# A change to a kernel

A Trainium2 kernel in raw Bass. Each change is traced through the code before it is run; then its result is given, and at the end why.

## The inputs

From the reference program:

~~~python
kernel_name = 'mk_adj_ffn_d1_adj_256_64fb1c'
~~~

The reference program's inputs, by name, type and shape:

~~~text
x: float32 [8, 2048, 256]
adj: int32 [8, 2048, 2048]
L0_gnn_W: float32 [512, 256]
L0_gnn_b: float32 [256]
L0_ffn_W_fx: float32 [512, 256]
L0_ffn_b_fx: float32 [512]
L0_ffn_W_x: float32 [512, 256]
L0_ffn_b_x: float32 [512]
L0_ffn_W_slice: float32 [64, 64]
L0_ffn_b_slice: float32 [64]
L0_ffn_temperature: float32 [1, 8, 1, 1]
L0_ffn_hy_in_w: float32 [1168, 512]
L0_ffn_hy_conv_w: float32 [640, 3]
L0_ffn_hy_conv_b: float32 [640]
L0_ffn_hy_dt_bias: float32 [8]
L0_ffn_hy_A_log: float32 [8]
L0_ffn_hy_D: float32 [8]
L0_ffn_hy_fcD_w: float32 [8, 512]
L0_ffn_hy_norm_w: float32 [512]
L0_ffn_hy_out_w: float32 [512, 512]
L0_ffn_out_w: float32 [256, 512]
L0_ffn_out_b: float32 [256]
~~~

## The kernel

This version passes the check below. Parts that the changes do not touch are left out, as marked.

~~~python
from contextlib import ExitStack
import concourse.bass as bass
from concourse import mybir
F32 = mybir.dt.float32
BF16 = mybir.dt.bfloat16
I32 = mybir.dt.int32
U32 = mybir.dt.uint32
ALU = mybir.AluOpType
ACT = mybir.ActivationFunctionType
AX_X = mybir.AxisListType.X
P = 128
B, N, C = 8, 2048, 256
H, HP, G = 8, 64, 64
DI = H * HP
NS = 64
# ... lines 16 to 21 stand in the diff
NSEG = N // SEG
CAND = S + 1
TOP = 32
ROWS = N + 1
LN_EPS = 1e-5
BIG = 3.0e38
TOTAL = B * TILES
MIX_PAIRS = 5
LAG = TILES + 2 * MIX_PAIRS
# ... lines 31 to 33 left out
def adj_ffn(nc, x, adj, gnn_w, gnn_b, wfx_t, b_fx, w_x, b_x, wslice_t, b_slice, temperature,
            in_w_t, conv_w, conv_b, dt_bias, a_log, d_skip, fcd_t, norm_w, hyout_t, out_w_t, out_b, out):
# ... lines 36 to 38 left out
    tables = [nc.dram_tensor(f"normed_table{j}", (ROWS, C), F32, kind="Internal").ap() for j in range(2)]
    x2_rows = nc.dram_tensor("x2_rows", (B * N, C), F32, kind="Internal").ap()
    turned = nc.dram_tensor("turned_weights", (B * N, DI), F32, kind="Internal").ap()
    with ExitStack() as ctx:
        def sb(name, shape, dt=F32):
            return ctx.enter_context(nc.sbuf_tensor("sb_" + name, shape, dt))
        def sem(name):
            return ctx.enter_context(nc.semaphore(name))
        bank = [ctx.enter_context(nc.psum_tensor(f"bank{i}", [P, 512], F32)) for i in range(8)]
        ident = sb("ident", [P, P])
        ones = sb("ones", [P, P])
# ... lines 50 to 56 left out
        shift = sb("shift", [G, K3, P])
# ... lines 58 to 61 left out
        bias_rows = sb("bias_rows", [P, CONV])
        blog, convb = bias_rows[0:1, 0:DI], bias_rows[32:33, :]
        wg_b, bout = bias_rows[64:65, 0:C], bias_rows[64:65, C:2 * C]
        wfx = sb("wfx", [P, 2, DI])
        bfx = sb("bfx", [G, DI])
        wlog = sb("wlog", [P, 2, DI])
        rtemp = sb("rtemp", [P, H])
        slice_pair = sb("slice_pair", [P, P])
        b_slice2 = sb("b_slice2", [1, P])
# ... lines 71 to 77 stand in the diff
        fcd = sb("fcd", [P, 4, H])
        normw = sb("normw", [P, 4])
        w_hyout = sb("w_hyout", [P, 4, DI])
        w_out = sb("w_out", [P, 4, C])
        adj_t = sb("adj_t", [P, N], I32)
# ... lines 83 to 87 left out
        cand_bit = sb("cand_bit", [P, CAND, SEG], I32)
        cand = sb("cand", [P, CAND, SEG])
# ... lines 90 to 97 stand in the diff
        h_t = sb("h_t", [P, 4, P])
        x2 = sb("x2", [P, 2, C])
# ... lines 100 to 110 left out
        expo = sb("expo", [P, DI])
        sw = sb("sw", [P, DI])
        swt_out = sb("swt_out", [P, 2, DI])
        sw_cur = sb("sw_cur", [P, 2, DI])
        out_t = sb("out_t", [P, 2, C])
        ln_x = sb("ln_x", [P, 2, C])
# ... lines 117 to 129 stand in the diff
        dt_v = sb("dt_v", [G, G])
# ... lines 131 to 149 stand in the diff
        first_x = gathered[:, 0, 0:TILES * C].rearrange("p (m c) -> p m c", m=TILES)
        first_stats = gathered[:, 1, 0:TILES * 6].rearrange("p (m c) -> p m c", m=TILES)
        first_mv = gathered[:, 1, TILES * 6:TILES * 8].rearrange("p (m c) -> p m c", m=TILES)
        first_rstd = gathered[:, 1, TILES * 8:TILES * 9]
        gathered_flat = gathered[:, :, :].rearrange("p s c -> p (s c)")
        last_sw = gathered_flat[:, 0:TILES * DI].rearrange("p (m c) -> p m c", m=TILES)
        last_x2 = gathered_flat[:, TILES * DI:TILES * (DI + C)].rearrange("p (m c) -> p m c", m=TILES)
        last_landed = [sem(f"last_landed{k}") for k in range(TILES // CHUNK)]
        last_stored = sem("last_stored")
        first_x_landed = [sem(f"first_x_landed{k}") for k in range(TILES // CHUNK)]
# ... lines 160 to 165 left out
        x_landed = [sem(f"x_landed{s}") for s in range(2)]
        xn_landed = [sem(f"xn_landed{s}") for s in range(2)]
# ... lines 168 to 173 stand in the diff
        slices_landed = sem("slices_landed")
        first_var_ready = sem("first_var_ready")
# ... lines 176 to 182 left out
        a_log_capped = sem("a_log_capped")
        neg_a_ready = sem("neg_a_ready")
# ... lines 185 to 190 stand in the diff
        h_psum = sem("h_psum")
        h_ready = sem("h_ready")
# ... lines 193 to 206 left out
        exp_ready = sem("exp_ready")
# ... lines 208 to 214 left out
        slices_psum = sem("slices_psum")
# ... lines 216 to 221 left out
        scanned = sem("scanned")
        xs_copied = sem("xs_copied")
# ... lines 224 to 229 stand in the diff
        conv_psum = sem("conv_psum")
        conv_exp = sem("conv_exp")
# ... lines 232 to 242 left out
        ot_psum = sem("ot_psum")
# ... lines 244 to 250 stand in the diff
            return not isinstance(m, int) or 0 <= m < TOTAL
        def pairs(eng, b, start, pair, *flags):
            if start < PAIRS - 3:
                with eng.Fori(start, PAIRS - 2) as i:
# ... lines 255 to 257 left out
            pair(b, PAIRS - 2, 2, *flags)
            pair(b, PAIRS - 1, 0, *flags)
        def over_batches(eng, pair):
# ... lines 261 to 269 left out
            for i in range(PAIRS):
# ... lines 271 to 296 left out
        def _(sp):
# ... lines 298 to 303 left out
            for j in range(2):
                sp.dma_start(tables[j][N:ROWS, :], zeros[:, :]).then_inc(zero_rows_stored, 16)
# ... lines 306 to 310 left out
            for k in range(TILES // CHUNK):
                rows = slice(k * CHUNK * P, (k + 1) * CHUNK * P)
                sp.wait_ge(first_normed, k + 1)
                sp.dma_start(tables[0][rows, :].rearrange("(m p) c -> p m c", p=P), first_x[:, k * CHUNK:(k + 1) * CHUNK, :]
# ... lines 315 to 319 left out
            sp.dma_start(rtemp[:, :], temperature.partition_broadcast(P)).then_inc(slices_landed, 16)
# ... lines 321 to 324 left out
            for dst, src in (
# ... lines 326 to 328 left out
                (bfx[:, :], b_fx.partition_broadcast(G)),
# ... lines 330 to 336 stand in the diff
                (neg_a[0:H, :], a_log),
                (neg_a[32:32 + H, :], a_log),
                (dskip[:, :], d_skip),
                (fcd[:, :, :], fcd_t.rearrange(chunks, p=P)),
# ... lines 341 to 346 left out
                sp.dma_start(dst, src).then_inc(weights_landed, 16)
# ... lines 348 to 353 stand in the diff
                sp.dma_start(sw_cur[:, s, :], turned[bass.ds(m * P, P), :]).then_inc(swcur_landed[s], 16)
# ... lines 355 to 360 left out
            def pair(b, i, prepare, finish, own):
                p = b * PAIRS + i
                for s in range(2):
                    n = 2 * p + s
                    sp.wait_ge(xn_free, n + 1)
                    sp.wait_ge(table_stored[s], 16 * (p + 2))
                    sp.dma_start(xn_t[:, s, :], tables[own][bass.ds((2 * i + s) * P, P), :]).then_inc(xn_landed[s], 16)
                    ending = to_finish(n, p, s) if finish else []
                    for j, (m, slot, q) in enumerate(ending):
                        if j >= 2:
                            store_finished(m - 2, slot)
                        load_to_finish(m, slot, q + 1)
                    if exists(n + 1):
# ... lines 374 to 379 stand in the diff
                                     ).then_inc(lnx_landed[slot], 16)
                    for slot, q in to_normalise(p, s, prepare):
                        row = (2 * i + s if prepare == 1 else 2 * (i + s) + slot) * P
                        sp.wait_ge(normed_ready, 2 * q + slot + 1)
                        sp.dma_start(tables[1 - own][bass.ds(row, P), :], ln_out[:, slot, :]
                                     ).then_inc(table_stored[slot], 16)
                    sp.wait_ge(x2_ready, n + 1)
                    sp.dma_start(x2_rows[bass.ds(n * P, P), :], x2[:, s, :]).then_inc(x2_stored[s], 16)
                    for m, slot, q in ending[-2:]:
                        store_finished(m, slot)
                    if exists(n + 6):
# ... lines 391 to 397 left out
            for k in range(TILES // CHUNK):
                rows = slice((TOTAL - TILES + k * CHUNK) * P, (TOTAL - TILES + (k + 1) * CHUNK) * P)
# ... lines 400 to 407 left out
            sp.wait_ge(last_stored, 16 * PAIRS)
            for s in range(2):
                sp.wait_ge(out_stored[s], 16 * ((TOTAL - TILES) // 2 + 1))
                sp.wait_ge(table_stored[s], 16 * (TOTAL // 2 + 1))
            sp.wait_ge(zero_rows_stored, 32)
        @block.gpsimd
        def _(pool):
            steps = [0]
            def stepped(ins):
                steps[0] += 1
                ins.then_inc(const_step, 1)
            def wait_steps():
                pool.wait_ge(const_step, steps[0])
            stepped(pool.memset(ident[:, :], 0.0))
            stepped(pool.memset(shift[:, :, :], 0.0))
            stepped(pool.memset(head_sel[:, :, :], 0.0))
            stepped(pool.memset(head_of_row[:, :], 0.0))
            stepped(pool.memset(ones[:, :], 1.0))
            stepped(pool.memset(ones_col[:, :], 1.0))
            stepped(pool.memset(eps_col[:, :], LN_EPS))
            stepped(pool.memset(dt_blocks[:, :], 0.0))
            stepped(pool.memset(ot_pair[:, :, :], 0.0))
# ... lines 430 to 435 stand in the diff
            for e in range(SEG):
                stepped(pool.memset(bit_mask[:, e:e + 1], 1 << (SEG - 1 - e)))
            wait_steps()
            def diagonal(view, base, pattern, fill=1.0):
                stepped(pool.affine_select(out=view, in_=view, compare_op=ALU.not_equal, fill=fill, base=base,
                                           pattern=pattern, channel_multiplier=1))
            diagonal(ident[:, :], 0, [[-1, P]])
            for e in range(SEG):
                diagonal(pack[:, e, :], 0, [[-1, P]], fill=float(1 << (SEG - 1 - e)))
            for k in range(K3):
# ... lines 446 to 453 left out
            for h in range(H):
                stepped(pool.tensor_tensor(delta[:, h, :], ident[:, 0:G], ident[:, G:P], ALU.add))
# ... lines 456 to 458 left out
            pool.wait_ge(first_table_stored, 16 * TILES // CHUNK)
            def pair(b, i, prepare, finish, own):
                p = b * PAIRS + i
                for s in range(2):
                    n = 2 * p + s
                    pool.wait_ge(table_stored[0], 16 * (PAIRS * (b + 1) + 1))
                    pool.wait_ge(table_stored[1], 16 * (PAIRS * (b + 1) + 1))
# ... lines 466 to 472 stand in the diff
                        ).then_inc(rows_gathered[s], 16)
            over_batches_by_table(pool, pair)
        @block.vector
        def _(v):
            def make_keys(m):
                v.wait_ge(bits_psum, m + 1)
                v.scalar_tensor_tensor(out=keys[:, :], in0=bank[7][:, C:2 * C], scalar=0.0, in1=seg_base[:, :],
                                       op0=ALU.is_gt, op1=ALU.mult)
                v.drain()
                v.tensor_tensor(keys[:, :], keys[:, :], bank[7][:, C:2 * C], ALU.add).then_inc(keys_ready, 1)
# ... lines 483 to 493 left out
            by_column = (first, cand[:, :, :].rearrange("p s e -> p (s e)"),
                         [min(8 * (r + 1), CAND) * SEG for r in range(TOP // 8)])
            def unpack_segments():
# ... lines 497 to 500 left out
                v.tensor_tensor(cand_bit[:, :, :], top_int[:, 0:CAND].unsqueeze(2).to_broadcast([P, CAND, SEG]),
                                bit_mask[:, :].unsqueeze(1).to_broadcast([P, CAND, SEG]), ALU.bitwise_and)
                v.drain()
                v.tensor_tensor(cand[:, :, :], top_base[:, 0:CAND].unsqueeze(2).to_broadcast([P, CAND, SEG]),
                                bit_index[:, :].unsqueeze(1).to_broadcast([P, CAND, SEG]), ALU.subtract)
                v.drain()
                v.scalar_tensor_tensor(out=cand[:, :, :].rearrange("p s e -> p (s e)"),
                                       in0=cand_bit[:, :, :].rearrange("p s e -> p (s e)"), scalar=0.0,
# ... lines 509 to 516 stand in the diff
            v.memset(slice_pair[:, :], 0.0)
            v.memset(w_dt[:, :, :], 0.0)
# ... lines 519 to 528 left out
            for s in range(2):
                v.sem_inc(table_stored[s], 16)
                v.sem_inc(table_stored[s], 16 * PAIRS)
                v.sem_inc(lnx_landed[s], 16 * PAIRS)
# ... lines 533 to 535 left out
            v.sem_inc(normed_ready, TILES)
# ... lines 537 to 575 left out
            v.wait_ge(weights_landed, 16 * N_WEIGHTS)
# ... lines 577 to 584 left out
            def finish_tile(m, s, q):
# ... lines 586 to 588 left out
                v.tensor_tensor(out_t[:, s, :], x2_back[:, s, :], bank[7][:, 0:C], ALU.add).then_inc(out_ready, 1)
            def head_maxima(m):
                v.wait_ge(logits_psum, m + 1)
                v.tensor_reduce(head_neg[:, :], bank[5][:, :].rearrange("p (h g) -> p h g", h=H), AX_X, ALU.max,
                                negate=True).then_inc(max_ready, 1)
            def slice_weights(m):
                v.wait_ge(exp_ready, m + 1)
                v.reciprocal(head_rec[:, :], head_sum[:, :])
                v.drain()
                v.tensor_tensor(sw[:, :].rearrange("p (h g) -> p h g", h=H),
                                expo[:, :].rearrange("p (h g) -> p h g", h=H),
                                head_rec[:, :].unsqueeze(2).to_broadcast([P, H, G]), ALU.mult
                                ).then_inc(sw_ready, 1)
            def add_norm(m, s):
                v.wait_ge(swt_kept, m + 3)
                v.tensor_tensor(norm_sum[:, :], norm_sum[:, :], norm_part[:, s, :], ALU.add).then_inc(norm_used, 1)
            def pair(b, i, prepare, finish, mixing):
# ... lines 606 to 618 stand in the diff
                    if exists(n - 2):
                        add_norm(n - 2, s)
                    if mixing:
                        mix_steps(b, i, s, 0)
                    if exists(n - 1):
                        head_maxima(n - 1)
                    if exists(n + 4):
                        make_keys(n + 4)
                    if exists(n + 2):
                        maximum_floor(s)
                    if exists(n + 4):
                        top32(by_segment, by_column)
                    elif exists(n + 3):
# ... lines 632 to 634 left out
                    if exists(n - 1):
# ... lines 636 to 639 left out
                    v.scalar_tensor_tensor(out=x2[:, s, :], in0=bank[4][:, 0:C], scalar=0.0, in1=x_t[:, s, :],
                                           op0=ALU.max, op1=ALU.add).then_inc(x2_ready, 1)
                    v.drain()
# ... lines 643 to 648 stand in the diff
                        mix_steps(b, i, s, 2)
            def copy_sums(done):
# ... lines 651 to 655 left out
                v.tensor_copy(tok_sum[:, 1, :], bank[1][:, :]).then_inc(sums_copied, 1)
            def slice_tokens(done):
                by_head = "p (h c) -> p h c"
                v.wait_ge(slices_psum, done)
                v.tensor_scalar(den[:, :], bank[6][0:G, 0:H], 1e-5, None, ALU.add)
                v.tensor_tensor(u[:, :].rearrange(by_head, h=H), bfx[:, :].rearrange(by_head, h=H),
                                bank[6][0:G, 0:H].unsqueeze(2).to_broadcast([G, H, HP]), ALU.mult)
                v.drain()
                v.reciprocal(rden[:, :], den[:, :])
                v.tensor_tensor(u[:, :], u[:, :], bank[2][0:G, :], ALU.add)
                v.drain()
                v.tensor_tensor(u[:, :].rearrange(by_head, h=H), u[:, :].rearrange(by_head, h=H),
# ... lines 668 to 677 stand in the diff
                v.scalar_tensor_tensor(out=dt_v[:, :], in0=dt_y[:, :], scalar=0.0, in1=dt_l[:, :],
                                       op0=ALU.max, op1=ALU.add)
                v.tensor_scalar(z_e, z_e, 1.0, None, ALU.add)
# ... lines 681 to 683 left out
                v.tensor_scalar(log_decay[:, :], dt_v[:, :], neg_a[:, 0:1], None, ALU.mult)
                v.drain()
                v.memset(log_decay[:, 0:1], -1e30).then_inc(log_decay_ready, 1)
                v.reciprocal(z_e, z_e)
                v.drain()
                v.tensor_tensor(z_r, z_r, z_e, ALU.mult)
            def conv_silu(done):
                v.wait_ge(conv_exp, done)
                for part, conv in ((slice(DI, CONV), bank[6][:, 0:2 * NS]), (slice(0, DI), prod)):
                    v.tensor_scalar(xbc[:, part], xbc[:, part], 1.0, None, ALU.add)
                    v.drain()
                    v.reciprocal(xbc[:, part], xbc[:, part])
                    v.drain()
                    last = v.tensor_tensor(xbc[:, part], xbc[:, part], conv, ALU.mult)
                    if part.start == DI:
                        last.then_inc(xbc_ready, 1)
                v.drain()
            def scan_decays(done):
                v.wait_ge(spread_psum, done)
                v.tensor_tensor_scan(prod, bank[2][:, :], delta[:, :, :].rearrange("p h t -> p (h t)"),
                                     0.0, ALU.mult, ALU.add).then_inc(scanned, 1)
            def mixing_weights(done):
                prod3 = prod.rearrange("p (h t) -> p h t", h=H)
                dt_col = bank[6][:, 256:256 + H]
                v.wait_ge(gram_psum, done)
                v.tensor_copy(gram[0:G, :], bank[6][0:G, 264:264 + G])
                v.tensor_copy(gram[G:P, :], bank[6][G:P, 264 + G:264 + P])
                v.drain()
                v.tensor_tensor(prod3, prod3, gram[:, :].unsqueeze(1).to_broadcast([P, H, G]), ALU.mult)
                v.drain()
                v.tensor_tensor(w_mix[0:G, :, 1:G], prod3[0:G, :, 0:G - 1],
                                dt_col[0:G].unsqueeze(2).to_broadcast([G, H, G - 1]), ALU.mult)
                v.tensor_tensor(w_mix[G:P, :, 0:G - 1], prod3[G:P, :, G - 2::-1],
                                dt_col[G:P].unsqueeze(2).to_broadcast([G, H, G - 1]), ALU.mult
                                ).then_inc(wmix_ready, 1)
            def gate(done):
                v.wait_ge(y_psum, done)
                v.tensor_tensor(y1[:, :].rearrange("p (h c) -> p h c", h=H),
                                xbc[0:G, 0:DI].rearrange("p (h c) -> p h c", h=H),
                                bank[6][0:G, 400:400 + H].unsqueeze(2).to_broadcast([G, H, HP]), ALU.mult)
                v.drain()
                v.tensor_tensor(y1[:, :], y1[:, :], bank[2][0:G, :], ALU.add)
                v.drain()
                v.tensor_tensor(yg, y1[:, :], z_r, ALU.mult)
                v.drain()
                v.tensor_tensor_reduce(out=ysq, in0=yg, in1=yg, scale=1.0, scalar=0.0,
                                       op0=ALU.mult, op1=ALU.add, accum_out=ss[:, :]).then_inc(ss_ready, 1)
            def divide_by_root(done):
                v.wait_ge(rs_ready, done)
                v.tensor_scalar(yg, yg, rs[:, 1:2], None, ALU.mult).then_inc(yg_ready, 1)
# ... lines 734 to 744 left out
                     (5, 0): (conv_silu,), (5, 2): (scan_decays,), (6, 1): (mixing_weights,), (7, 0): (gate,),
                     (7, 1): (divide_by_root,), (8, 1): (pair_outputs,), (9, 2): (keep_mix,)}
# ... lines 747 to 752 stand in the diff
            add_norm(TOTAL - 2, 0)
# ... lines 754 to 759 left out
            for j in range(TILES):
                if j % CHUNK == 0:
                    v.wait_ge(last_landed[j // CHUNK], 32)
                v.wait_ge(final_psum, TOTAL - TILES + j + 3)
                v.tensor_tensor(last_x2[:, j, :], last_x2[:, j, :], bank[LAST_BANKS[j % 4]][:, 0:C], ALU.add
                                ).then_inc(out_ready, 1)
        @block.scalar
        def _(act):
# ... lines 768 to 777 left out
            def normalise1(m, s, q):
                act.wait_ge(table_stored[s], 16 * (q + 1))
# ... lines 780 to 803 left out
            def exponentials(m):
# ... lines 805 to 809 left out
                last.then_inc(exp_ready, 1)
# ... lines 811 to 831 left out
            def pair(b, i, prepare, finish, mixing):
                p = b * PAIRS + i
                for s in range(2):
# ... lines 835 to 842 left out
                    if exists(n + 5):
                        make_mask(n + 5)
                    for slot, q in to_normalise(p, s, prepare):
                        normalise1(2 * q + slot, slot, q)
                    if mixing:
                        mix_steps(b, i, s, 1)
                    if exists(n - 1):
# ... lines 850 to 857 left out
            def copy_sums(done):
# ... lines 859 to 864 stand in the diff
            def softplus(done):
# ... lines 866 to 871 left out
                nc.scalar.activation(z_e, bank[2][0:G, :], ACT.Exp, scale=-1.0)
                nc.scalar.activation(z_r, bank[2][0:G, :], ACT.Copy).then_inc(z_used, 1)
# ... lines 874 to 881 left out
            def conv_exps(done):
                act.wait_ge(conv_psum, done)
                nc.scalar.activation(xbc[:, 0:DI], bank[2][:, :], ACT.Exp, scale=-1.0)
                nc.scalar.activation(xbc[:, DI:CONV], bank[6][:, 0:2 * NS], ACT.Exp, scale=-1.0)
                nc.scalar.activation(prod, bank[2][:, :], ACT.Copy).then_inc(conv_exp, 1)
            def copy_bc(done):
                act.wait_ge(spread_psum, done)
                nc.scalar.activation(bc_t, bank[6][0:G, 0:2 * P], ACT.Copy).then_inc(spread_copied, 1)
# ... lines 890 to 915 left out
            for at in sorted(steps):
                if keep_mix in steps[at]:
                    act.wait_ge(final_psum, TOTAL - TILES + 2)
# ... lines 919 to 921 left out
        def _(pe):
            mm = nc.tensor.matmul
# ... lines 924 to 927 left out
            def turn(bank_cols, source, size=P):
                return mm(bank_cols, source, ident[0:size, 0:size], start=True, stop=True)
            def finish_tile(m, s, loads, mixes):
                pe.wait_ge(mix_ready, mixes)
                pe.wait_ge(swcur_landed[s], 16 * loads)
                for k in range(4):
                    last = mm(bank[7][:, 0:C], sw_cur[:, s, k * P:(k + 1) * P], mix[:, k, :],
                              start=(k == 0), stop=(k == 3))
                last.then_inc(final_psum, 1)
            def pack_bits(m):
                pe.wait_ge(masked, m + 1)
                if not isinstance(m, int) or m > 0:
                    pe.wait_ge(keys_ready, m)
                for e in range(SEG):
                    last = mm(bank[7][:, C:2 * C], pack[:, e, :], mask[:, e, :], start=(e == 0), stop=(e == SEG - 1))
                last.then_inc(bits_psum, 1)
            def add_slices(m, s):
                pe.wait_ge(sw_ready, m + 1)
                for k in range(4):
                    last = nc.tensor.transpose(bank[3][:, k * P:(k + 1) * P], sw[:, k * P:(k + 1) * P], ident[:, :])
                last.then_inc(swt_psum, 1)
# ... lines 949 to 954 stand in the diff
            pe.wait_ge(slices_landed, 16 * N_SLICE_LOADS)
            for k in range(2):
                for m in range(4):
                    last = mm(bank[3 + k][:, m * P:(m + 1) * P], w_x_raw[:, m, k * P:(k + 1) * P], slice_pair[:, :],
                              start=True, stop=True)
                last.then_inc(setup_psum, 1)
            for m in range(4):
                mm(bank[5][0:1, m * P:(m + 1) * P], bx_col[:, m:m + 1], slice_pair[:, :], start=True, stop=False)
                last = mm(bank[5][0:1, m * P:(m + 1) * P], ones[0:1, 0:1], b_slice2[:, :], start=False, stop=True)
# ... lines 964 to 968 left out
            pe.sem_inc(final_psum, 2)
# ... lines 970 to 975 stand in the diff
                    n = 2 * p + s
                    pe.wait_ge(swt_kept, n + 1)
                    pe.wait_ge(xn_landed[s], 16 * (p + 1))
                    for k in range(2):
                        last = nc.tensor.transpose(bank[3][:, k * P:(k + 1) * P], xn_t[:, s, k * P:(k + 1) * P],
                                                   ident[:, :])
                    last.then_inc(xn_free, 1)
                    ending = to_finish(n, p, s) if finish else []
                    for m, slot, q in ending:
                        pe.wait_ge(keys_ready, n + 4 if exists(n + 4) else TOTAL)
                        pe.wait_ge(out_ready, m + 2)
                        finish_tile(m, slot, q + 1, b - 1 if mixing else b)
                    if mixing:
                        mix_steps(b, i, s, 0)
                    pe.wait_ge(agg_ready, n + 1)
                    for k in range(2):
                        last = nc.tensor.transpose(bank[3][:, (2 + k) * P:(3 + k) * P], agg_f[:, k * P:(k + 1) * P],
                                                   ident[:, :])
                    last.then_inc(h_psum, 1)
                    pe.wait_ge(h_ready, n + 1)
# ... lines 996 to 1001 stand in the diff
                        pack_bits(n + 5)
# ... lines 1003 to 1006 left out
                    if exists(n - 1):
                        add_slices(n - 1, 1 - s)
                    pe.wait_ge(xn2_ready, n + 1)
                    for k in range(2):
                        last = nc.tensor.transpose(bank[4][:, C + k * P:C + (k + 1) * P],
# ... lines 1012 to 1022 stand in the diff
                              stop=True, skip_group_check=True)
                last.then_inc(sums_psum, 1)
            def slice_tokens(done):
                pe.wait_ge(sums_copied, 2 * done)
                if not isinstance(done, int) or done < B:
                    open_sums()
                for h in range(H):
                    cols = slice(h * HP, (h + 1) * HP)
                    for k in range(2):
                        mm(bank[2][0:G, cols], tok_sum[:, k, cols], wfx[:, k, cols], start=(k == 0), stop=(k == 1))
                for j in range(2):
                    last = mm(bank[6][0:G, 0:H].rearrange("p (m j) -> p j m", j=2)[:, j, :],
                              ident[:, j * G:(j + 1) * G], snorm[:, :], start=True, stop=True)
                last.then_inc(slices_psum, 1)
# ... lines 1037 to 1047 left out
            def project_gate(done):
# ... lines 1049 to 1051 left out
                for k in range(4):
                    last = mm(bank[2][0:G, :], u_t[:, k, :], w_in[:, k, 0:DI], start=(k == 0), stop=(k == 3))
                last.then_inc(zdt_psum, 1)
            def convolve(done):
                pe.wait_ge(z_used, done)
                for dst, c0, c1 in ((bank[2][:, :], 0, DI), (bank[6][:, 0:2 * NS], DI, CONV)):
                    for k in range(K3):
                        mm(dst, shift[:, k, :], v3[:, k, c0:c1], start=(k == 0), stop=False)
                    last = mm(dst, ones[32:33, :], convb[:, c0:c1], start=False, stop=True)
                last.then_inc(conv_psum, 1)
            def spread(done):
                pe.wait_ge(decay_ready, done)
                pe.wait_ge(xbc_ready, done)
                for h in range(H):
                    mm(bank[2][:, h * G:(h + 1) * G], head_sel[:, h, :], decay[:, :], start=True, stop=True)
                mm(bank[6][:, 256:256 + H], dt_blocks[:, :], head_of_row[:, :], start=True, stop=True)
                for j in range(2):
                    last = turn(bank[6][0:G, j * P:(j + 1) * P], xbc[:, DI + j * NS:DI + (j + 1) * NS])
                last.then_inc(spread_psum, 1)
            def correlate(done):
                pe.wait_ge(scanned, done)
                pe.wait_ge(spread_copied, done)
                for k in range(4):
                    turn(bank[2][:, k * G:(k + 1) * G], xbc[0:G, k * P:(k + 1) * P], G)
                mm(bank[6][:, 264:264 + P], bc_t[:, 0:P], bc_t[:, P:2 * P], start=True, stop=True
                   ).then_inc(gram_psum, 1)
            def outputs(done):
                pe.wait_ge(xs_copied, done)
                pe.wait_ge(wmix_ready, done)
                for k in range(4):
                    mm(bank[6][0:G, 400:400 + H], xs_t[:, k, :], fcd[:, k, :], start=(k == 0), stop=False)
                mm(bank[6][0:G, 400:400 + H], ones[0:1, 0:G], dskip[:, :], start=False, stop=True)
                for h in range(H):
                    last = mm(bank[2][0:G, h * HP:(h + 1) * HP], w_mix[:, h, :], xbc[:, h * HP:(h + 1) * HP],
                              start=True, stop=True)
                last.then_inc(y_psum, 1)
            def turn_outputs(done):
                pe.wait_ge(yg_ready, done)
                for k in range(4):
                    last = turn(bank[6][:, k * G:(k + 1) * G], yg[:, k * P:(k + 1) * P], G)
                last.then_inc(ygt_psum, 1)
            def project_out(done):
                pe.wait_ge(ygt_ready, done)
                for m in range(4):
                    for k in range(4):
                        last = mm(bank[2][:, m * G:(m + 1) * G], w_hyout[:, k, m * P:(m + 1) * P], yg_t[:, k, :],
                                  start=(k == 0), stop=(k == 3))
                last.then_inc(ot_psum, 1)
            def make_mix(done):
                pe.wait_ge(ot_ready, done)
                for m in range(3):
                    dst = bank[2][:, m * C:(m + 1) * C] if m < 2 else bank[6][:, 0:C]
                    mm(dst, ot_pair[:, m, :], w_out[:, m, :], start=True, stop=False)
                    last = mm(dst, ones[64:65, :], bout, start=False, stop=True)
                last.then_inc(mix_psum, 1)
            def end_mix(done):
                pe.wait_ge(mix_half, done)
                mm(bank[2][:, 0:C], ot_pair[:, 3, :], w_out[:, 3, :], start=True, stop=False)
                mm(bank[2][:, 0:C], ones[64:65, :], bout, start=False, stop=True).then_inc(mix3_psum, 1)
# ... lines 1111 to 1124 left out
            for j in range(TILES):
                if j % CHUNK == 0:
                    pe.wait_ge(last_landed[j // CHUNK], 32)
                pe.wait_ge(out_ready, max(TOTAL - TILES + j - 4 + 3, TOTAL - TILES + 2))
# ... lines 1129 to 1161 left out
~~~

## The check

Each version is built for the chip and then run in the instruction-level simulator with its race detector on. The run must end, and the outputs must be finite and agree with the reference within bounds. A version can fail by a data race, a semaphore race, a deadlock, NaN or inf, wrong values, a read of memory that it has not written, or a refusal by the build. The simulator fills memory that was never written with NaN and refuses most reads of bytes that still belong to an earlier tile. The race detector takes semaphore waits and drains, with what follows from them, as order. Queue order serves between TensorE's matmuls and transposes, except in the row-tile case below; on another engine it does not order a compute instruction's write after an earlier compute instruction's read, whatever the distance. It also counts as data races, when nothing orders them, two engines on one PSUM bank and 32-partition quadrant, reads included; two matmuls from different row tiles of one tiling mode into one bank and quadrant; and two Pool instructions in which different Q7 cores both read or both write the same 16 partitions, the cores being counted from each operand's start partition. A wait on an engine's compute instruction covers its earlier compute instructions. Most reads of SBUF or PSUM bytes last written under another tensor's name are refused, padding included.

## Change 1, to the kernel above

~~~diff
--- before.py
+++ after.py
@@ -16,6 +16,7 @@
 CONV = DI + 2 * NS
 K3 = 3
 S = 25
+GATHERS = S - 1
 TILES = N // P
 PAIRS = TILES // 2
 SEG = 8
@@ -71,7 +72,13 @@
         bx_col = sb("bx_col", [P, 4])
         w_in = sb("w_in", [P, 4, 2 * DI + 2 * NS])
         w_dt = sb("w_dt", [P, 4, G])
-        conv_bc = sb("conv_bc", [G, CONV * K3])
+        shared = sb("shared", [P, CONV * K3])
+        conv_bc = shared[0:G, :]
+        tok_sum = shared[:, 0:2 * DI].rearrange("p (k c) -> p k c", k=2)
+        xbc, prod = shared[:, 0:CONV], shared[:, CONV:CONV + DI]
+        xs_t = shared[:, CONV + DI:CONV + DI + 4 * G].rearrange("p (m c) -> p m c", m=4)
+        bc_t = shared[0:G, CONV + DI + 4 * G:CONV + DI + 4 * G + 2 * P]
+        gram = shared[:, CONV + DI + 4 * G + 2 * P:CONV + DI + 5 * G + 2 * P]
         dt_b = sb("dt_b", [G, 1])
         neg_a = sb("neg_a", [G, 1])
         dskip = sb("dskip", [1, H])
@@ -90,8 +97,11 @@
         first = sb("first", [P, TOP])
         indices = sb("indices", [P, 2, TOP], U32)
         floor = sb("floor", [P, 2])
-        gathered = sb("gathered", [P, 2, S * C])
-        agg = sb("agg", [P, C])
+        gathered = sb("gathered", [P, 2, GATHERS * C])
+        pick_table = sb("pick_table", [P, TILES, C])
+        pick_sel = sb("pick_sel", [P, TILES, P])
+        pick_id = sb("pick_id", [P, TILES])
+        pick_key = sb("pick_key", [P, 2])
         agg_f = sb("agg_f", [P, C])
         x_t = sb("x_t", [P, 2, C])
         xn_t = sb("xn_t", [P, 2, C])
@@ -117,13 +127,12 @@
         ln_out = sb("ln_out", [P, 2, C])
         moments1 = sb("moments1", [P, 4])
         rstd1 = sb("rstd1", [P, 4])
-        tok_sum = sb("tok_sum", [P, 2, DI])
         snorm = sb("snorm", [P, 4])
         den = sb("den", [G, H])
         rden = sb("rden", [G, H])
         u = sb("u", [G, DI])
         u_t = sb("u_t", [P, 4, G])
-        v3 = sb("v3", [G, K3, CONV])
+        v3 = conv_bc.rearrange("p (c k) -> p k c", k=K3)
         dt_y = sb("dt_y", [G, G])
         dt_a = sb("dt_a", [G, G])
         dt_l = sb("dt_l", [G, G])
@@ -131,19 +140,14 @@
         dt_blocks = sb("dt_blocks", [G, P])
         log_decay = sb("log_decay", [G, G])
         decay = sb("decay", [G, G])
-        xbc = sb("xbc", [P, CONV])
-        gram = sb("gram", [P, G])
         w_mix = sb("w_mix", [P, H, G])
         z_e = sb("z_e", [G, DI])
         z_r = sb("z_r", [G, DI])
-        prod = sb("prod", [P, DI])
-        bc_t = sb("bc_t", [G, 2 * P])
-        xs_t = sb("xs_t", [P, 4, G])
         y1 = u
         ss = sb("ss", [G, 1])
         rs = sb("rs", [G, 2])
         yg_t = u_t
-        z_e, z_r, prod, bc_t, yg, ysq = (t[:, :] for t in (z_e, z_r, prod, bc_t, z_e, z_r))
+        z_e, z_r, yg, ysq = (t[:, :] for t in (z_e, z_r, z_e, z_r))
         ot_pair = sb("ot_pair", [P, 4, P])
         mix = sb("mix", [P, 4, C])
         w_x_raw = mix[:, :, :]
@@ -168,6 +172,7 @@
         lnx_landed = [sem(f"lnx_landed{s}") for s in range(2)]
         table_stored = [sem(f"table_stored{s}") for s in range(2)]
         zero_rows_stored = sem("zero_rows_stored")
+        pick_landed = sem("pick_landed")
         rows_gathered = [sem(f"rows_gathered{s}") for s in range(2)]
         out_stored = [sem(f"out_stored{s}") for s in range(2)]
         weights_landed = sem("weights_landed")
@@ -185,6 +190,10 @@
         adj_used = sem("adj_used")
         indices_ready = sem("indices_ready")
         gather_free = sem("gather_free")
+        pick_keyed = sem("pick_keyed")
+        key_spread = sem("key_spread")
+        selected = sem("selected")
+        picks_psum = sem("picks_psum")
         gathers_begun = sem("gathers_begun")
         agg_ready = sem("agg_ready")
         normed_ready = sem("normed_ready")
@@ -224,6 +233,7 @@
         mix3_psum = sem("mix3_psum")
         mix_half = sem("mix_half")
         v3_ready = sem("v3_ready")
+        taps_landed = sem("taps_landed")
         softplus_parts = sem("softplus_parts")
         log_decay_ready = sem("log_decay_ready")
         decay_ready = sem("decay_ready")
@@ -244,7 +254,7 @@
         ot_ready = sem("ot_ready")
         mix_psum = sem("mix_psum")
         mix_ready = sem("mix_ready")
-        N_WEIGHTS = 20
+        N_WEIGHTS = 19
         N_SLICE_LOADS = 7
         block = ctx.enter_context(nc.Block())
         def exists(m):
@@ -330,7 +340,6 @@
                 (w_in[:, :, :], in_w_t[:, 0:DI + CONV].rearrange(chunks, p=P)),
                 (w_dt[:, :, 0:H], in_w_t[:, DI + CONV:DI + CONV + H].rearrange(chunks, p=P)),
                 (w_dt[:, :, 32:32 + H], in_w_t[:, DI + CONV + H:].rearrange(chunks, p=P)),
-                (conv_bc[:, :], conv_w.partition_broadcast(G)),
                 (convb, conv_b),
                 (dt_b[0:H, :], dt_bias),
                 (dt_b[32:32 + H, :], dt_bias),
@@ -348,6 +357,10 @@
             for m in range(3, 6):
                 load_adjacency(m)
             sp.wait_ge(first_table_stored, 16 * TILES // CHUNK)
+            def load_picks(table):
+                sp.dma_start(pick_table[:, :, :], table[0:N, :].rearrange("(p m) c -> p m c", m=TILES)
+                             ).then_inc(pick_landed, 16)
+            load_picks(tables[0])
             def load_to_finish(m, s, loads):
                 sp.wait_ge(final_psum, m + 1)
                 sp.wait_ge(swt_stored[s], 16 * loads + 16)
@@ -374,6 +387,11 @@
                         sp.wait_ge(x_free, n + 1)
                         sp.dma_start(x_t[:, 1 - s, :], x_rows[bass.ds((n + 1) * P, P), :]
                                      ).then_inc(x_landed[1 - s], 16)
+                    if isinstance(i, int) and i == PAIRS - 1 and s == 1 and exists(n + 1):
+                        for slot in range(2):
+                            sp.wait_ge(table_stored[slot], 16 * (PAIRS * (b + 2) + 1))
+                        sp.wait_ge(picks_psum, n + 1)
+                        load_picks(tables[1 - own])
                     for slot, q in to_normalise(p, s, prepare):
                         sp.wait_ge(normed_ready, 2 * q + slot - 1)
                         sp.dma_start(ln_x[:, slot, :], x_rows[bass.ds((2 * q + slot) * P, P), :]
@@ -430,6 +448,8 @@
             stepped(pool.memset(w_mix[:, :, :], 0.0))
             stepped(pool.iota(seg_base[:, :], pattern=[[-256, NSEG]], base=256 * NSEG, channel_multiplier=0,
                               allow_small_or_imprecise_dtypes=True))
+            stepped(pool.iota(pick_id[:, :], pattern=[[-1, TILES]], base=N, channel_multiplier=-TILES,
+                              allow_small_or_imprecise_dtypes=True))
             stepped(pool.iota(bit_index[:, :], pattern=[[1, SEG]], base=0, channel_multiplier=0,
                               allow_small_or_imprecise_dtypes=True))
             stepped(pool.memset(pack[:, :, :], 0.0))
@@ -466,7 +486,7 @@
                     pool.wait_ge(gather_free, n + 1)
                     pool.wait_ge(indices_ready, n + 1)
                     pool.sem_inc(gathers_begun, 1)
-                    for k in range(S):
+                    for k in range(GATHERS):
                         pool.indirect_dma_start(
                             out=gathered[:, s, k * C:(k + 1) * C], out_offset=None, in_=tables[own],
                             in_offset=bass.IndirectOffsetOnAxis(ap=indices[:, s, k:k + 1], axis=0),
@@ -509,8 +529,16 @@
                                        in1=cand[:, :, :].rearrange("p s e -> p (s e)"),
                                        op0=ALU.is_gt, op1=ALU.mult)
             def table_indices(s):
-                v.tensor_scalar(indices[:, s, 0:S], first[:, 0:S], -1.0, float(N), ALU.mult, ALU.add
+                v.tensor_scalar(indices[:, s, 0:GATHERS], first[:, 0:GATHERS], -1.0, float(N), ALU.mult, ALU.add
                                 ).then_inc(indices_ready, 1)
+                v.tensor_copy(pick_key[:, s:s + 1], first[:, GATHERS:S]).then_inc(pick_keyed, 1)
+            def select_rows(m):
+                v.wait_ge(key_spread, m + 1)
+                if not isinstance(m, int) or m > 0:
+                    v.wait_ge(picks_psum, m)
+                v.tensor_tensor(pick_sel[:, :, :], bank[5][:, 0:P].unsqueeze(1).to_broadcast([P, TILES, P]),
+                                pick_id[:, :].unsqueeze(2).to_broadcast([P, TILES, P]), ALU.is_equal
+                                ).then_inc(selected, 1)
             def maximum_floor(s):
                 v.tensor_scalar(floor[:, s:s + 1], first[:, S:S + 1], 0.0, -BIG, ALU.is_gt, ALU.mult)
             v.memset(zeros[:, :], 0.0)
@@ -606,13 +634,15 @@
                 p = b * PAIRS + i
                 for s in range(2):
                     n = 2 * p + s
-                    v.wait_ge(rows_gathered[s], 16 * S * (p + 1))
+                    v.wait_ge(rows_gathered[s], 16 * GATHERS * (p + 1))
                     if exists(n + 2):
                         table_indices(s)
-                    v.tensor_reduce(agg[:, :], gathered[:, s, :].rearrange("p (k c) -> p c k", k=S), AX_X, ALU.max
+                    v.tensor_reduce(agg_f[:, :], gathered[:, s, :].rearrange("p (k c) -> p c k", k=GATHERS), AX_X, ALU.max
                                     ).then_inc(gather_free, 1)
                     v.drain()
-                    v.tensor_scalar(agg_f[:, :], agg[:, :], floor[:, s:s + 1], None, ALU.max).then_inc(agg_ready, 1)
+                    v.wait_ge(picks_psum, n + 1)
+                    v.scalar_tensor_tensor(out=agg_f[:, :], in0=agg_f[:, :], scalar=floor[:, s:s + 1],
+                                           in1=bank[4][:, C:2 * C], op0=ALU.max, op1=ALU.max).then_inc(agg_ready, 1)
                     ending = to_finish(n, p, s) if finish else []
                     for m, slot, q in ending:
                         finish_tile(m, slot, q)
@@ -643,6 +673,8 @@
                     v.bn_stats(stats2[:, :], x2[:, s, :]).then_inc(x_free, 1)
                     v.drain()
                     v.bn_aggr(mv2[:, :], stats2[:, :]).then_inc(ln2_var_ready, 1)
+                    if exists(n + 1):
+                        select_rows(n + 1)
                     if exists(n + 4):
                         unpack_segments()
                     if mixing:
@@ -668,10 +700,10 @@
                                 rden[:, :].unsqueeze(2).to_broadcast([G, H, HP]), ALU.mult).then_inc(u_ready, 1)
             def conv_taps(done):
                 v.wait_ge(v_psum, done)
-                taps = conv_bc[:, :].rearrange("p (c k) -> p k c", k=K3)
+                v.wait_ge(taps_landed, 16 * done)
                 for k in range(K3):
-                    v.tensor_tensor(v3[:, k, 0:DI], bank[2][0:G, :], taps[:, k, 0:DI], ALU.mult)
-                    last = v.tensor_tensor(v3[:, k, DI:CONV], bank[6][0:G, 0:2 * NS], taps[:, k, DI:CONV], ALU.mult)
+                    v.tensor_tensor(v3[:, k, 0:DI], bank[2][0:G, :], v3[:, k, 0:DI], ALU.mult)
+                    last = v.tensor_tensor(v3[:, k, DI:CONV], bank[6][0:G, 0:2 * NS], v3[:, k, DI:CONV], ALU.mult)
                 last.then_inc(v3_ready, 1)
             def decays(done):
                 v.wait_ge(softplus_parts, done)
@@ -747,6 +779,7 @@
             def mix_steps(b, i, s, point):
                 for step in steps.get((2 * i + s, point), ()):
                     step(b)
+            select_rows(0)
             over_batches(v, pair)
             head_maxima(TOTAL - 1)
             slice_weights(TOTAL - 1)
@@ -859,6 +892,8 @@
                 act.wait_ge(sums_psum, done)
                 nc.scalar.activation(tok_sum[:, 0, :], bank[0][:, :], ACT.Copy).then_inc(sums_copied, 1)
             def copy_u(done):
+                act.wait_ge(slices_psum, done)
+                act.dma_start(conv_bc, conv_w.partition_broadcast(G)).then_inc(taps_landed, 16)
                 act.wait_ge(ut_psum, done)
                 nc.scalar.activation(u_t[:, :, :], bank[6][:, 0:4 * G].rearrange("p (m g) -> p m g", m=4), ACT.Copy
                                      ).then_inc(ut_ready, 1)
@@ -949,6 +984,19 @@
                 for k in range(2):
                     mm(bank[k][:, :], xn2[:, s, k * P:(k + 1) * P], sw[:, :], start=False, stop=False,
                        skip_group_check=True)
+            def spread_keys(m, s):
+                pe.wait_ge(pick_keyed, m + 1)
+                if not isinstance(m, int) or m > 1:
+                    pe.wait_ge(exp_ready, m - 1)
+                mm(bank[5][:, 0:P], pick_key[:, s:s + 1].to_broadcast([P, P]), ident[:, :], start=True, stop=True
+                   ).then_inc(key_spread, 1)
+            def pick_rows(m, batch):
+                pe.wait_ge(pick_landed, 16 * (batch + 1))
+                pe.wait_ge(selected, m + 1)
+                for j in range(TILES):
+                    last = mm(bank[4][:, C:2 * C], pick_sel[:, j, :], pick_table[:, j, :], start=(j == 0),
+                              stop=(j == TILES - 1))
+                last.then_inc(picks_psum, 1)
             pe.wait_ge(consts_ready, 1)
             pack_bits(0)
             pack_bits(1)
@@ -970,6 +1018,8 @@
             pe.sem_inc(xn_free, 2)
             pe.wait_ge(setup_done, 1)
             pe.wait_ge(weights_landed, 16 * N_WEIGHTS)
+            spread_keys(0, 0)
+            pick_rows(0, 0)
             def pair(b, i, prepare, finish, mixing):
                 p = b * PAIRS + i
                 for s in range(2):
@@ -996,6 +1046,8 @@
                     for k in range(4):
                         mm(bank[4][:, 0:C], h_t[:, k, :], wg[:, k, :], start=(k == 0), stop=False)
                     mm(bank[4][:, 0:C], ones[64:65, :], wg_b, start=False, stop=True).then_inc(gnn_psum, 1)
+                    if exists(n + 1):
+                        spread_keys(n + 1, 1 - s)
                     if finish:
                         pe.wait_ge(out_ready, ending[-1][0] + 3)
                     if exists(n + 5):
@@ -1012,11 +1064,15 @@
                                                    xn2[:, s, k * P:(k + 1) * P], ident[:, :])
                     last.then_inc(xn2t_psum, 1)
                     pe.wait_ge(xn2t_ready, n + 1)
+                    if exists(n + 1):
+                        pe.wait_ge(selected, n + 2)
                     for k in range(2):
                         mm(bank[5][:, :], xn2_t[:, k, :], wlog[:, k, :], start=(k == 0), stop=False)
                     mm(bank[5][:, :], ones[0:1, :], blog, start=False, stop=True).then_inc(logits_psum, 1)
                     if mixing:
                         mix_steps(b, i, s, 2)
+                    if exists(n + 1):
+                        pick_rows(n + 1, b + 1 if isinstance(i, int) and i == PAIRS - 1 and s == 1 else b)
             def close_sums(done):
                 for k in range(2):
                     last = mm(bank[k][:, :], zeros[0:1, 0:P], zeros[0:1, 0:1].to_broadcast([1, DI]), start=False,
~~~

### Trace

1. Diff, in order.
- `GATHERS = 24`.
- `shared` [128, 1920] now carries conv_bc, tok_sum, xbc, prod, xs_t, bc_t and gram; v3 becomes a view of conv_bc.
- `gathered` shrinks; agg goes; pick_table, pick_sel, pick_id and pick_key are added.
- Semaphores added: pick_landed, pick_keyed, key_spread, selected, picks_psum, taps_landed. N_WEIGHTS becomes 19.
- SP: one load leaves the list, `load_picks` is added at the start and at each batch end.
- Pool: iota for pick_id, 24 gathers.
- DVE: pick_key copy, `select_rows`, agg merged with bank 4 columns 256:512, taps in place.
- ACT: issues the conv_bc DMA in copy_u.
- PE: `spread_keys` (bank 5), `pick_rows` (bank 4 upper half).

2. Layout of `shared`. CONV=640, DI=512, G=64, P=128. tok_sum 0:1024; xbc 0:640; prod 640:1152; xs_t 1152:1408; bc_t 1408:1664; gram 1664:1728; width 1920. Views that live together (xbc, prod, xs_t, bc_t, gram) are disjoint. All bear one tensor name.

3. Does the taps DMA overwrite a live tok_sum? ACT waits `slices_psum, done`, raised by the last matmul of PE's slice_tokens, after every tok_sum read in that queue. The DVE and ACT writes of tok_sum precede through `sums_copied, 2 * done`. Columns 1024:1920 were last used by the previous batch's mixing. Its DVE reads lead through wmix_ready, ss_ready and yg_ready to PE, then to sums_psum. Ordered.

4. Taps to DVE: `taps_landed, 16 * done`; one DMA per done, so 16 at done=1 and 128 at done=8. conv_taps reads and writes the same element in each instruction; the three k values interleave at stride 3 and share no byte. conv_exps then overwrites xbc and prod after conv_psum, which follows PE's last v3 read. PE waiting for v3_ready lies in left-out lines; the name and bank 2's reuse make no new demand there.

5. Next batch's copy_sums over old xbc and prod: PE `outputs` reads xbc before y_psum; DVE gate reads it before ss_ready, and that chain reaches PE before sums_psum. ACT and DVE both sit behind sums_psum, so the same-engine write after read on DVE has a semaphore path.

6. Weights: one list entry is removed and the wait becomes 19. Matches.

7. Gathered aliases: 2×6144 = 12288 floats; last_x2 ends at 16×(512+256) = 12288. Exact fit. first_x needs 4096 and the statistics 144, both inside their slots.

8. Space: removed 2048+1024+7680+4096+7680+2560+256+2048+1024+1024 = 29440 bytes. Added 7680+16384+8192+64+8 = 32328. Growth is about 2.9 KB; the total cannot be formed from printed lines.

9. Arithmetic of the pick. `indices = N - first`, so the key is N−row. pick_id[p,j] = 2048−16p−j; the table view `(p m)` with m=16 puts row 16p+j at [p,j]. Matches. spread_keys: lhsT is the key column broadcast, rhs the identity, so out[m,n] = key[n]. pick_rows sums sel[p,j,n]·table[p,j,c], the one matching row. Key 0 matches nothing and yields 0, which is what row N of the table (zeros) gave. All sums have one nonzero term; keys up to 2048 stay exact.

10. Operand rules: select_rows has one PSUM input; the agg merge has one PSUM input; outputs are SBUF. Each matmul writes at most 256 columns of one bank.

11. pick_key slots. Tile n+2's key is written at iteration n into slot s. Its last reader, spread_keys(n), raised key_spread n+1, which DVE met in select_rows(n) at iteration n−1. pick_keyed: tiles 0 and 1 come from the setup's table_indices calls (left out, but indices_ready counted the same way), then one per iteration; spread_keys(n+1) needs n+2, reached at iteration n−1.

12. Bank 5. spread_keys(n+1) overwrites logits(n−1); it waits `exp_ready, m - 1` = n, meaning exponentials of tile n−1, themselves behind head_maxima through max_ready. For m=1 no logits exist yet. logits(n) follows `selected, n + 2`, so DVE's read is complete. No second engine meets the bank unordered.

13. Bank 4 upper half. pick_rows(n+1) follows xn2t_ready n+1, so the transposes have been copied out; x2's read of the lower half preceded xn2. DVE reads picks at n+1 after picks_psum n+2. PE's next bank 4 write is the gnn matmul, behind agg_ready. Its `start=True` clears bits across the bank, harmless since the pick sum is closed and already read.

14. agg_f is now written by the reduce, earlier than before. Could PE still read tile n−1's agg_f? DVE's x2 step of n−1 used bank 4's gnn result, issued by PE after its agg_f transposes. Ordered. The drain separates reduce and merge.

15. pick_sel: select_rows(n+1) waits picks_psum n+1, the pick matmuls of tile n. Closed.

16. pick_table. Batch 0: 16 on pick_landed, PE waits 16. At i=7, s=1, SP waits table_stored ≥ 16·(8(b+2)+1). For b=0 that is 272: initial 16+128, plus eight stores of 16 per slot. Are some of these stores still behind it in SP's own queue? The last pair is called with prepare 0, and pair 6 with prepare 2 stores rows 12 to 15, so all have been issued. Then picks_psum n+1 = 16 frees the table, being raised at the end of iteration 14. PE waits 16·(b+2) = 32 for tile 16. The last batch skips by exists(128).

17. DRAM order: batch b+1 stores into the table that batch b's pick load read; PE waited pick_landed, and SP waited picks_psum after it. Ordered.

18. Cycle through the new PE wait? exp_ready n comes from ACT's exponentials(n−1), after ACT's `mix_steps(b, i, s, 0)`. PE's next items are an out_ready wait, pack_bits(n+5) and left-out lines 1003 to 1006, then add_slices(n−1), which already needed exp_ready n through sw_ready. A cycle needs an ACT step at point 0 waiting for a PE step in 1003 to 1006 of the same iteration. The schedules of ACT and PE are left out, so this stays unshown. ACT's make_mask(n+5) needs at most pack_bits(n+4), issued one iteration earlier.

19. Start: PE's spread_keys(0,0) needs only setup keys; select_rows(0) sits before DVE's loop; load_picks precedes SP's loop. DVE at n=0 waits picks_psum 1, delivered before PE's loop. No cycle is visible.

20. Weighing: no printed line gives a fault. The riskiest access is spread_keys reusing bank 5, closed by `pe.wait_ge(selected, n + 2)` and `exp_ready, m - 1`. The remaining risk is a hang through the unseen mixing schedule, then SBUF space. The forecast is a pass.

Verdict before the run: it passes the check (chance of passing: 72 in 100).

### Result

The version passed the check.

## Why change 1 passed

A near version failed with a data race:

~~~text
PsumBankConflict: PSUM bank conflict (core 0): PE WRITE(bank6) and the earlier DVE READ(bank6) both use PSUM bank 6, partitions 0-31, and nothing orders them: the earlier instruction is DVE instruction #755 and engine PE is only synchronized with DVE instructions through #734.
Prior Instruction I-6494 : DVE TensorTensor wait:S[picks_psum]>=18 out=[dt.float32@sb_pick_sel_set:[[2048, 128], [1, 2048]]] in=[dt.float32@bank6_set+384:[[512, 128], [0, 16], [1, 128]], dt.float32@sb_pick_id_set:[[16, 128], [1, 16], [0, 128]]] op=AluOpType.is_equal  update:S[selected]++1
[cut]
~~~

From that version to this one (the hunks that bear on the fault; 4 others are left out):

~~~diff
--- before.py
+++ after.py
@@ -537,5 +537,5 @@
                 if not isinstance(m, int) or m > 0:
                     v.wait_ge(picks_psum, m)
-                v.tensor_tensor(pick_sel[:, :, :], bank[6][:, 3 * P:4 * P].unsqueeze(1).to_broadcast([P, TILES, P]),
+                v.tensor_tensor(pick_sel[:, :, :], bank[5][:, 0:P].unsqueeze(1).to_broadcast([P, TILES, P]),
                                 pick_id[:, :].unsqueeze(2).to_broadcast([P, TILES, P]), ALU.is_equal
                                 ).then_inc(selected, 1)
@@ -987,7 +987,7 @@
             def spread_keys(m, s):
                 pe.wait_ge(pick_keyed, m + 1)
-                if not isinstance(m, int) or m > 0:
-                    pe.wait_ge(selected, m)
-                mm(bank[6][:, 3 * P:4 * P], pick_key[:, s:s + 1].to_broadcast([P, P]), ident[:, :], start=True, stop=True
+                if not isinstance(m, int) or m > 1:
+                    pe.wait_ge(exp_ready, m - 1)
+                mm(bank[5][:, 0:P], pick_key[:, s:s + 1].to_broadcast([P, P]), ident[:, :], start=True, stop=True
                    ).then_inc(key_spread, 1)
             def pick_rows(m, batch):
@@ -1065,4 +1065,6 @@
                     last.then_inc(xn2t_psum, 1)
                     pe.wait_ge(xn2t_ready, n + 1)
+                    if exists(n + 1):
+                        pe.wait_ge(selected, n + 2)
                     for k in range(2):
                         mm(bank[5][:, :], xn2_t[:, k, :], wlog[:, k, :], start=(k == 0), stop=False)
~~~

The easiest place to break is the bank that carries the spread key. The near version put it in `bank[6][:, 3 * P:4 * P]`. The message names DVE TensorTensor #755, waiting for picks_psum 18, as the bank 6 reader: `select_rows(18)`, issued at n = 17. PE then writes bank 6 while synchronized with DVE only through #734. The PE writer is cut. It is likely a mixing matmul, since those use bank 6 and PE reached `pick_rows`, with its wait on `selected`, only after `mix_steps(b, i, s, 2)`. Disjoint columns do not help: the deciding rule, in the check's statement and the PSUM skill page, is order per bank and 32-partition quadrant.

The passing version reads `bank[5][:, 0:P]`. After the spread, PE's next printed bank 5 write is the logits group, behind `pe.wait_ge(selected, n + 2)`. That covers `select_rows(n + 1)`. In the other direction, `pe.wait_ge(exp_ready, m - 1)` holds the spread until tile n-1's logits have been consumed. The new selected wait also stands before the point 2 mixing steps. Whether it alone would have cured the bank 6 placement was not run.

On a chip. No chip run of this version is shown, and a pass in the simulator leaves that open.

The trace in hindsight. The forecast was right. Step 12 decided it: it took bank 5 in both directions, with `exp_ready, m - 1` before the spread and `selected, n + 2` before the logits. Step 18 names too few ways to a cycle: DVE's `mix_steps(b, i, s, 0)` stands before `head_maxima(n - 1)`, which feeds exp_ready n, so a DVE step at point 0 waiting for a PE step in lines 1003 to 1006 of the same iteration would close one too. The recounts agree: 29440 bytes removed and 32328 added, 12288 floats in `gathered`, 272 on `table_stored` at b = 0, lowest `pick_id` value 1. Step 4's v3_ready wait, step 11's setup keys, step 16's `to_normalise` and step 18's mixing schedules rest partly on left-out lines. The pass settles step 8's open space total, and for the simulator step 18's possible cycle.

To carry over. When a new small matmul result is parked in spare columns of a shared PSUM bank, find the next access by each other engine to that bank and quadrant, reads included and whatever its columns, and name the wait before it that covers the new reader.
